# A change to a kernel

A Trainium2 kernel in Tile. Each change is traced through the code before it is run; then its result is given, and at the end why.

## The inputs

The reference program's inputs, by name, type and shape:

~~~text
x: float32 [625, 512]
src: int32 [20625]
dst: int32 [20625]
edge_type_2: int32 [20625]
L0_gnn_basis1: float32 [30, 512, 512]
L0_gnn_att1: float32 [2, 30]
L0_gnn_gate_w1: float32 [2, 512, 1]
L0_gnn_root1: float32 [512, 512]
L0_gnn_bias1: float32 [512]
L0_gnn_basis2: float32 [30, 512, 512]
L0_gnn_att2: float32 [2, 30]
L0_gnn_gate_w2: float32 [2, 512, 1]
L0_gnn_root2: float32 [512, 512]
L0_gnn_bias2: float32 [512]
L0_mix_W_qkv: float32 [512, 1536]
L0_mix_W_out: float32 [512, 512]
L0_mix_b_out: float32 [512]
L0_ffn_Wr: float32 [512, 8]
L0_ffn_br: float32 [8]
L0_ffn_W1: float32 [8, 512, 512]
L0_ffn_b1: float32 [8, 512]
L0_ffn_W2: float32 [8, 512, 512]
L0_ffn_b2: float32 [8, 512]
L1_gnn_W1: float32 [512, 128]
L1_gnn_b1: float32 [128]
L1_gnn_a1s: float32 [128]
L1_gnn_a1d: float32 [128]
L1_gnn_Wsk1: float32 [512, 128]
L1_gnn_bsk1: float32 [128]
L1_gnn_g1: float32 [128]
L1_gnn_be1: float32 [128]
L1_gnn_Wh1: float32 [16, 128, 512]
L1_gnn_bh1: float32 [16, 512]
L1_gnn_Wh2: float32 [16, 512, 128]
L1_gnn_bh2: float32 [16, 128]
L1_gnn_Wsk2: float32 [128, 1024]
L1_gnn_bsk2: float32 [1024]
L1_gnn_W2: float32 [128, 1024]
L1_gnn_b2: float32 [1024]
L1_gnn_a2s: float32 [1024]
L1_gnn_a2d: float32 [1024]
L1_gnn_g2: float32 [1024]
L1_gnn_be2: float32 [1024]
L1_gnn_Wsk3: float32 [1024, 512]
L1_gnn_bsk3: float32 [512]
L1_gnn_W3: float32 [1024, 512]
L1_gnn_b3: float32 [512]
L1_gnn_a3s: float32 [512]
L1_gnn_a3d: float32 [512]
L1_gnn_g3: float32 [512]
L1_gnn_be3: float32 [512]
L1_mix_Wq: float32 [512, 512]
L1_mix_Wkv: float32 [1024, 512]
L1_ffn_Wg: float32 [512, 8]
L1_ffn_W1: float32 [8, 512, 128]
L1_ffn_b1: float32 [8, 128]
L1_ffn_W2: float32 [8, 128, 512]
L1_ffn_b2: float32 [8, 512]
~~~

## The kernel

This version passes the check below. Parts that the changes do not touch are left out, as marked.

~~~python
from contextlib import ExitStack
import concourse.bass as bass
import concourse.tile as tile
from concourse import mybir
from concourse.masks import make_identity, make_upper_triangular
from concourse._compat import with_exitstack
F32 = mybir.dt.float32
F16 = mybir.dt.float16
BF = mybir.dt.bfloat16
I32 = mybir.dt.int32
AF = mybir.ActivationFunctionType
OP = mybir.AluOpType
AX = mybir.AxisListType
PSUM = bass.MemoryType.PSUM
N = 625
P = 125
NT = 5
D = 512
KD = 4
NE = 165
ODG = 11
NW = 626
PACK = 4096
GROUP = 28
NB = 30
# ... lines 26 to 31 stand in the diff
def cols(t):
    return slice(t * P, (t + 1) * P)
def ks(k):
    return slice(k * 128, (k + 1) * 128)
@with_exitstack
def kernel_body(ctx: ExitStack, tc: tile.TileContext, A, out: bass.AP):
    nc = tc.nc
    const = ctx.enter_context(tc.tile_pool(name="const", bufs=1))
    w8 = ctx.enter_context(tc.tile_pool(name="w8", bufs=4, side="right"))
    small = ctx.enter_context(tc.tile_pool(name="small", bufs=3))
    x = const.tile([P, NT, D], F32, name="x")
    xv = const.tile([P, NT, 4 * 129], F32, name="xn")
    xn = xv[:, :, :D]
    xnT = const.tile([128, KD, N], F32, name="xnT")
    cnt0 = const.tile([P, NT, N], F32, name="cnt0")
    cnt1 = const.tile([P, NT, N], F32, name="cnt1")
    ident = const.tile([128, 128], F32, name="ident")
    make_identity(nc, ident)
    eps5 = const.tile([128, 1], F32, name="eps5")
# ... lines 51 to 57 stand in the diff
        turn[0] += 1
        if scalar_only[0] or turn[0] % 2:
            nc.scalar.copy(dst, src)
        else:
            nc.vector.tensor_copy(dst, src)
    def load_w(src, name="w"):
        k = src.shape[0] // 128
        t = w8.tile([128, k, src.shape[1]], F32, tag="w", name=name)
        nc.sync.dma_start(t, src.rearrange("(k p) m -> p k m", p=128))
        return t
    def load_small(pool, src, name):
        t = pool.tile(list(src.shape), F32, name=name)
        nc.sync.dma_start(t, src)
        return t
    def load_row(pool, src, name, p=P):
        t = pool.tile([p, src.shape[0]], F32, name=name)
        nc.sync.dma_start(t, src.partition_broadcast(p))
        return t
    def load_row_sum(pool, a, b, name):
        t = load_row(pool, a, name)
        u = load_row(pool, b, name + "_b")
        nc.gpsimd.tensor_add(t, t, u)
        return t
    def layernorm(src, width, dst, g=None, be=None, leaky=False, tiles=range(NT)):
        for t in tiles:
            n = (width + BANK - 1) // BANK
            w = width // n
            st = small.tile([P, n, 6], F32, name="ln_st")
            for i in range(n):
                nc.vector.bn_stats(st[:, i, :], src(t)[:, i * w:(i + 1) * w])
            mv = small.tile([P, 2], F32, name="ln_mv")
            nc.vector.bn_aggr(mv, st)
            sd = small.tile([P, 1], F32, name="ln_sd")
            nc.scalar.activation(sd, mv[:, 1:2], AF.Sqrt, bias=eps5[:P])
            rs = small.tile([P, 1], F32, name="ln_rs")
            nc.vector.reciprocal(rs, sd)
            d = dst(t)
            if g is None:
                nc.vector.tensor_scalar(d, src(t), mv[:, 0:1], rs, op0=OP.subtract, op1=OP.mult)
            else:
                nc.vector.scalar_tensor_tensor(d, src(t), mv[:, 0:1], g, op0=OP.subtract, op1=OP.mult)
                nc.vector.scalar_tensor_tensor(d, d, rs, be, op0=OP.mult, op1=OP.add)
            if leaky:
                nc.vector.scalar_tensor_tensor(d, d, 0.2, d, op0=OP.mult, op1=OP.max)
    def transpose_rows(psum, src, dst, t, k0=0):
        n = src.shape[1] // 128
        pt = psum.tile([128, n, 128], F32, name="ps1")
        for k in range(n):
            nc.tensor.transpose(pt[:, k, :P], src[:, ks(k)], ident[:P, :P])
        evac(dst[:, k0:k0 + n, cols(t)], pt[:, :, :P])
    def mm_nodes(ps, pairs):
        m = pairs[0][0].shape[1]
        for lo, hi in ((0, BANK), (BANK, N)):
            for i, (l, r) in enumerate(pairs):
                nc.tensor.matmul(ps[:m, lo:hi], l, r[:, lo:hi], start=(i == 0),
                                 stop=(i == len(pairs) - 1))
    def mm(ps, pairs):
        for i, (l, r) in enumerate(pairs):
            nc.tensor.matmul(ps, l, r, start=(i == 0), stop=(i == len(pairs) - 1))
    def feature_map(ps, dst, pool, p, **kw):
        n = dst.shape[-1]
# ... lines 119 to 121 left out
        nc.vector.scalar_tensor_tensor(dst, ps, 0.0, e[:p, :n], op0=OP.max, op1=OP.add)
    esrc = ctx.enter_context(ExitStack())
    wpool = esrc.enter_context(tc.tile_pool(name="wmix", bufs=1))
    keep = esrc.enter_context(tc.tile_pool(name="keepA", bufs=2))
    featA = esrc.enter_context(tc.tile_pool(name="featA", bufs=1))
    basis_pool = esrc.enter_context(tc.tile_pool(name="basis", bufs=3))
    stage_pool = esrc.enter_context(tc.tile_pool(name="stage", bufs=2))
    rowsA = esrc.enter_context(tc.tile_pool(name="rowsA", bufs=1))
    adj = ExitStack()
    epool = adj.enter_context(tc.tile_pool(name="edges", bufs=1))
    ohp = adj.enter_context(tc.tile_pool(name="onehot", bufs=9))
    dec = adj.enter_context(tc.tile_pool(name="decode", bufs=1))
    aps = adj.enter_context(tc.tile_pool(name="adj_ps", bufs=1, space=PSUM))
    early2 = adj.enter_context(tc.tile_pool(name="ps2a", bufs=1, space=PSUM))
    early1 = adj.enter_context(tc.tile_pool(name="ps1a", bufs=2, space=PSUM))
    mps = adj.enter_context(tc.tile_pool(name="mix_ps", bufs=2, space=PSUM))
    banks = [early2, early1, lambda: mps.tile([128, D], F32, name="mix")]
    def two_banks():
        return banks[0].tile([128, 2 * BANK], F32, name="ps2")
    def one_bank():
        return banks[1].tile([128, BANK], F32, name="ps1")
    def mix_bank():
        return banks[2]()
    edges_i = epool.tile([P, 3, NE], I32, name="edges_i")
    for i, n in enumerate(("dst", "src", "edge_type_2")):
        for p in (slice(0, 112), slice(112, P)):
            nc.sync.dma_start(edges_i[p, (1, 0, 2)[i], :], A[n].rearrange("(p c) -> p c", p=P)[p])
    for p in (slice(0, 112), slice(112, P)):
# ... lines 150 to 161 left out
    nc.gpsimd.iota(iota_i, pattern=[[1, NW]], base=0, channel_multiplier=0)
    iota = epool.tile([P, NW], F16, name="iota")
# ... lines 164 to 193 left out
    def decode_fields(main, tail):
# ... lines 195 to 197 left out
        mx = dec.tile([P, 2], F32, name="vmax")
# ... lines 199 to 203 left out
        for k in range(10):
            part = dec.tile([P, NW], I32, name="part", bufs=3)
            nc.vector.tensor_scalar(part, vi, 2 * k, 3, op0=OP.arith_shift_right, op1=OP.bitwise_and)
            nc.scalar.activation((cnt1 if k % 2 else cnt0)[:, k // 2, :], part[:, :N], AF.Copy,
                                 accum_out=sums[:, k:k + 1])
# ... lines 209 to 212 left out
    def not_counts(tot):
        ps = one_bank()
        nc.tensor.matmul(ps[:1, :1], ones, tot, start=True, stop=True)
        flag = const.tile([1, 1], I32, name="flag")
        nc.vector.tensor_scalar(flag, ps[:1, :1], float(P * NE), None, op0=OP.not_equal)
        return flag
    def count_any():
        for t in range(NT):
# ... lines 221 to 223 left out
            while c0 < NE:
# ... lines 225 to 227 left out
                for c in range(c0, c1):
                    od = ohp.tile([P, 128], BF, name="od", bufs=1)
                    nc.vector.tensor_scalar(od, iota[:, :128], dt_[:, c:c + 1], None, op0=OP.is_equal)
                    os_ = ohp.tile([P, NW], BF, name="os")
                    nc.vector.tensor_scalar(os_, iota, edges[:, 0, c:c + 1], edges[:, 2, c:c + 1],
                                            op0=OP.is_equal, op1=OP.mult)
                    nc.tensor.matmul(main, od, os_[:, :BANK], start=c == c0, stop=c == c1 - 1)
                    nc.tensor.matmul(tail, od, os_[:, BANK:], start=c == c0, stop=c == c1 - 1)
                vi = dec.tile([P, NW], I32, name="vi")
                nc.scalar.copy(vi[:, :BANK], main[:P])
                nc.scalar.copy(vi[:, BANK:], tail[:P])
                for dst, op, arg in ((cnt1, OP.arith_shift_right, 12), (cnt0, OP.bitwise_and, PACK - 1)):
                    part = dec.tile([P, NW], I32, name="part", bufs=3)
                    nc.vector.tensor_single_scalar(part, vi, arg, op)
                    if c0 == 0:
                        nc.vector.tensor_copy(dst[:, t, :], part[:, :N])
                    else:
                        nc.vector.tensor_add(dst[:, t, :], dst[:, t, :], part[:, :N])
                c0 = c1
    def mix_bases_1(wpool):
        w = wpool.tile([128, 2, KD * D], F32, name="wmix")
        src = A["L0_gnn_basis1"].rearrange("b (i c) o -> i b c o", c=BROWS)
        acc = [None]
        def step(q):
# ... lines 252 to 254 left out
            bt = basis_pool.tile([128, KD, D], F32, name="basis")
            for j in range(4):
                nc.sync.dma_start(bt[:k, j, :], src[i0 + j, b0:b0 + n])
# ... lines 258 to 262 left out
            if g == 1:
                sg = stage_pool.tile([128, D], F32, name="stage")
                nc.scalar.copy(sg, acc[0])
                for j in range(4):
                    k, p0 = (i0 + j) // 16, 8 * ((i0 + j) % 16)
                    nc.gpsimd.dma_start(w[p0:p0 + 8, :, k * D:(k + 1) * D], sg[32 * j:32 * j + 16, :])
        return w, [lambda q=q: step(q) for q in range(32)]
    def mix_bases_2(wpool):
        w = wpool.tile([128, 2, KD * D], F32, name="wmix")
        for b in range(NB):
            bt = basis_pool.tile([128, KD, D], F32, name="basis")
            nc.sync.dma_start(bt, A["L0_gnn_basis2"][b].rearrange("(k p) o -> p k o", p=128))
            bf = bt.rearrange("p k o -> p (k o)")
            for r in range(2):
# ... lines 277 to 279 left out
                else:
                    nc.vector.scalar_tensor_tensor(w[:, r, :], bf, c, w[:, r, :], op0=OP.mult, op1=OP.add)
        return w
    def nodes_tile(pool, name):
        return pool.tile([P, NT, D], F32, tag="a", name=name)
# ... lines 285 to 288 left out
    def key_value_sums(kvb, kphi, v, p):
        ps = one_bank()
        mm(ps[:, :129], [(kphi[:, t, ks(p)], v[:, t, 129 * p:129 * p + 129]) for t in range(NT)])
        for j in range(2):
            h = slice(64 * j, 64 * j + 64)
            nc.vector.tensor_copy(kvb[h, p, h], ps[h, h])
            nc.vector.tensor_copy(kvb[h, p, 128 + j:129 + j], ps[h, 128:129])
    def mixed_values(r, z, qT, kvb, t, times=None):
        ps = two_banks()
        for p in range(4):
            c = BANK * (p // 2) + 130 * (p % 2)
            mm(ps[:P, c:c + 130], [(qT[:, p, cols(t)], kvb[:, p, :])])
# ... lines 301 to 304 left out
        if times:
            nc.vector.tensor_scalar_mul(z, z, times)
        for b in range(2):
            nc.vector.tensor_mul(r[:, 256 * b:256 * b + 256].rearrange("p (i j e) -> p i j e", i=2, j=2),
                                 o[:, b, :, :128].rearrange("p i (j e) -> p i j e", e=64),
                                 z4[:, b, :, :, None].to_broadcast([P, 2, 2, 64]))
# ... lines 311 to 317 stand in the diff
        mm(ps[:P], [(xnT[:, k, cols(t)], wk[:, k, :]) for k in range(KD)])
        feature_map(ps[:P], kphi[:, t, :D], dec, P, tag="part", bufs=3)
    def value(t):
        ps = one_bank()
        mm(ps[:P], [(xnT[:, k, cols(t)], wv[:, k, :]) for k in range(KD)])
        d = ones_column(v[:, t, :])
        nc.scalar.copy(d[:, :, :128], ps[:P].rearrange("p (a b) -> p a b", b=128))
        nc.gpsimd.memset(d[:, :, 128:129], 1.0)
    def query(m):
        ps = two_banks()
        mm_nodes(ps, [(wq[:, k, ks(m)], xnT[:, k, :]) for k in range(KD)])
# ... lines 329 to 336 left out
    for n in BGROUPS:
        k = BROWS * n
        pick = rowsA.tile([NB, 128], F32, name="att_pick")
        nc.vector.tensor_copy(pick[:, :k].rearrange("p (b c) -> p b c", b=n),
                              ident[:NB, b0:b0 + n, None].to_broadcast([NB, n, BROWS]))
        ps = one_bank()
        nc.tensor.matmul(ps[:k, :2], pick[:, :k], attT, start=True, stop=True)
        mask = rowsA.tile([128, BROWS], F32, name="att_mask", bufs=2)
        nc.vector.tensor_reduce(mask[:k], ident[:k, :k].rearrange("p (b c) -> p c b", b=n), AX.X, OP.add)
# ... lines 346 to 349 left out
        att1.append(a)
        b0 += n
    gwp = []
    for i in range(2):
# ... lines 354 to 356 left out
        gwp.append(g)
    strips = rowsA.tile([128, 2], F32, name="strips")
    nc.vector.tensor_reduce(strips, ident.rearrange("p (k c) -> p c k", k=4)[:, 0:2, :], AX.X, OP.add)
    wm1, steps = mix_bases_1(wpool)
    def mix(n=1):
        for step in steps[:n]:
            step()
# ... lines 364 to 368 left out
    layernorm(lambda t: x[:, t, :], D, lambda t: xn[:, t, :])
    count_group(2)
    for t in range(NT):
        transpose_rows(early1, xn[:, t, :], xnT, t)
    for g in range(2, NE // ODG):
# ... lines 374 to 382 left out
        for _ in range(0 if g == 2 else 2 if g in (5, 8) else 1):
# ... lines 384 to 386 left out
    for p in range(4):
        key_value_sums(kvb, kphi, v, p)
        mix(p % 2)
    flag = not_counts(tot)
    in_order.__exit__(None, None, None)
    again = nc.values_load(flag, min_val=0, max_val=1)
    with tc.If(again > 0):
        count_any()
    adj.close()
# ... lines 396 to 401 stand in the diff
    in_order = tc.manual_schedule(engines={mybir.EngineType.PE})
    in_order.__enter__()
    bias1 = load_row(tmpA, A["L0_gnn_bias1"], "bias1")
    root2 = load_w(A["L0_gnn_root2"], "root2")
    wout = load_w(A["L0_mix_W_out"], "wout")
    def gate_sums(psg, layer, t):
        ps = one_bank()
        for k in range(KD):
            nc.tensor.matmul(ps[32 * k:32 * k + 32, :P], gwp[layer - 1][:, k, :], xnT[:, k, cols(t)],
# ... lines 411 to 413 left out
        return lambda: mm(psg[:P, 2 * t:2 * t + 2], [(g, strips)])
# ... lines 415 to 418 left out
    def aggregated(layer, gate, between=lambda: None):
        yT = []
        for r, cnt in ((0, cnt0), (1, cnt1)):
            gx = nodes_tile(act, f"gx{layer}_{r}")
            for t in range(NT):
                nc.scalar.activation(gx[:, t, :], xn[:, t, :], AF.Copy, scale=gate[:, t, r:r + 1])
            y = keep.tile([128, KD, N], F32, tag="a", name=f"yT{layer}_{r}")
            for m in range(KD):
                ps = two_banks()
                mm_nodes(ps, [(gx[:, t, ks(m)], cnt[:, t, :]) for t in range(NT)])
                evac(y[:, m, :], ps[:, :N])
                between()
            yT.append(y)
        return yT
    def dense(ps, pairs, first, last):
        for i, (l, r) in enumerate(pairs):
            nc.tensor.matmul(ps[:P], l, r, start=first and i == 0, stop=last and i == len(pairs) - 1)
    def relation_pairs(yT, wm, t):
        return [(yT[r][:, k, cols(t)], wm[:, r, k * D:(k + 1) * D]) for r in range(2) for k in range(KD)]
    psg = one_bank()
    waiting = None
    for t in range(NT):
        late = gate_sums(psg, 1, t)
        if waiting:
            waiting()
        waiting = late
# ... lines 445 to 448 left out
    waiting = None
    for t in range(NT):
        r = attn[:, t, :]
        z = small.tile([P, 8], F32, name="z")
        mixed_values(r, z, qT, kvb, t)
        if waiting:
            waiting()
        waiting = lambda r=r, t=t: transpose_rows(ps1, r, qT, t)
# ... lines 457 to 461 left out
    for n in ("L0_gnn_bias2", "L0_mix_b_out"):
        row = stage_pool.tile([128, D], F32, name="stage")
# ... lines 464 to 467 left out
    psg = one_bank()
    sums = []
    for t in range(NT):
        ps = one_bank()
        dense(ps, [(xnT[:, k, cols(t)], root[:, k, :]) for k in range(KD)], True, False)
        if t:
            transpose_rows(ps1, xn[:, t - 1, :], xnT, t - 1)
        dense(ps, relation_pairs(yT1, wm1, t), False, True)
        with tc.high_priority(offset=400):
            nc.vector.tensor_add(xn[:, t, :], ps[:P], bias1)
            nc.scalar.activation(xn[:, t, :], xn[:, t, :], AF.Relu)
        if sums:
            sums.pop()()
        if t:
            sums.append(gate_sums(psg, 2, t - 1))
    def own_pairs(t):
        return ([(xnT[:, k, cols(t)], root2[:, k, :]) for k in range(KD)]
                + [(attnT[:, k, cols(t)], wout[:, k, :]) for k in range(KD)])
    begun = {0: one_bank()}
    dense(begun[0], own_pairs(0), True, False)
    transpose_rows(ps1, xn[:, 4, :], xnT, 4)
    begun[1] = one_bank()
# ... lines 490 to 492 left out
    gate = gates_of(psg)
    yT2 = aggregated(2, gate)
    xd = tc.dram_tile([(8 + EXTRA) * 128, D], F32, name="xd")
    yd = tc.dram_tile([(8 + EXTRA) * 128, D], F32, name="yd")
    zero = stage_pool.tile([128, D], F32, name="stage")
# ... lines 498 to 522 stand in the diff
        nc.sync.dma_start(t, w[e].rearrange("(k p) m -> p k m", p=128))
        return t
    def load_expert(i, e):
        pool = w8 if i % 6 < 2 else wexp
# ... lines 527 to 534 stand in the diff
            dense(ps, own_pairs(t), True, False)
        if t > 1:
            routed(t - 2)
        dense(ps, relation_pairs(yT2, wm2, t), False, True)
        with tc.high_priority(offset=400):
            nc.vector.tensor_add(x[:, t, :], x[:, t, :], ps[:P])
            layernorm(lambda t: x[:, t, :], D, lambda t: xn[:, t, :], tiles=[t])
# ... lines 542 to 551 stand in the diff
        for t in range(NT):
            transpose_rows(ps1, xn[:, t, :], xnT, t)
    def softmax8(pool, ps, bias=None):
        lg = pool.tile([P, NT, 8], F32, name="lg")
        if bias is None:
            nc.vector.tensor_copy(lg, ps)
        else:
            nc.vector.tensor_add(lg, ps, bias)
        mx = pool.tile([P, NT], F32, name="mx")
        nc.vector.tensor_reduce(mx, lg, AX.X, OP.max)
        nc.vector.tensor_sub(lg, lg, mx[:, :, None].to_broadcast([P, NT, 8]))
        nc.scalar.activation(lg, lg, AF.Exp)
        sm = pool.tile([P, NT], F32, name="sm")
        nc.vector.tensor_reduce(sm, lg, AX.X, OP.add)
        nc.vector.reciprocal(sm, sm)
        nc.vector.tensor_mul(lg, lg, sm[:, :, None].to_broadcast([P, NT, 8]))
        return lg
    def router(pool, wr, bias=None):
        ps = one_bank()
        for t in range(NT):
            mm(ps[:P, 8 * t:8 * t + 8], [(xnT[:, k, cols(t)], wr[:, 8 * k:8 * k + 8]) for k in range(KD)])
        return softmax8(pool, ps[:P, :8 * NT].rearrange("p (t e) -> p t e", e=8), bias)
    for t in range(NT):
        nc.gpsimd.tensor_add(cnt0[:, t, :], cnt0[:, t, :], cnt1[:, t, :])
# ... lines 576 to 606 stand in the diff
        nc.vector.tensor_scalar(xe, n_e, 128.0, None, op0=OP.is_gt)
        for k in range(2, EXTRA + 1):
            nc.vector.scalar_tensor_tensor(xe, n_e, 128.0 * k, xe, op0=OP.is_gt, op1=OP.add)
        ends = [rows.tile([P, 8], F32, name=f"ends{i}") for i in range(3)]
        cur = xe
        for i, sh in enumerate((1, 2, 4)):
            nc.vector.tensor_copy(ends[i][:, :sh], cur[:, :sh])
            nc.vector.tensor_add(ends[i][:, sh:], cur[:, sh:], cur[:, :8 - sh])
# ... lines 615 to 621 stand in the diff
        pr = rows.tile([P, NT, 8], F32, name="pr")
        nc.vector.tensor_mul(pr, oh, first[:, None, :].to_broadcast([P, NT, 8]))
        nc.vector.tensor_reduce(lo, pr, AX.X, OP.add)
# ... lines 625 to 634 stand in the diff
                                    blocks[:1, :, None].to_broadcast([1, EXTRA, 8]), OP.is_le)
            eid = rows.tile([1, EXTRA], F32, name="eid")
            nc.vector.tensor_reduce(eid, done, AX.X, OP.add)
            eid_i = rows.tile([1, EXTRA], I32, name="eid_i")
            nc.vector.tensor_scalar(eid_i, eid, 7.0, None, op0=OP.min)
            more = rows.tile([1, 1], I32, name="more")
            nc.vector.tensor_scalar(more, cur[:1, 7:8], float(SURE), None, op0=OP.is_gt)
            nc.vector.tensor_sub(lg, lg, mx[:, :, None].to_broadcast([P, NT, 8]))
            nc.scalar.activation(lg, lg, AF.Exp)
            top = rows.tile([P, NT], F32, name="top")
            nc.vector.tensor_reduce(top, lg, AX.X, OP.add)
            nc.vector.reciprocal(top, top)
            return eid_i, more, top
        scatters = []
        for t in range(NT):
            sc = nc.gpsimd.indirect_dma_start(
                out=xd, out_offset=bass.IndirectOffsetOnAxis(ap=slot[:, t:t + 1], axis=0),
                in_=xn[:, t, :], in_offset=None)
            for other in scatters:
                tc.declare_no_dep(sc.ins, other.ins, reason="no slot is used twice")
# ... lines 655 to 667 stand in the diff
                bias = b1[:, 4 * i:4 * i + 4]
                nc.sync.dma_start(brow, A["L0_ffn_b2"][i].partition_broadcast(128))
            else:
                e = nc.values_load(eid_i[:, i - 8:i - 7], engines=(mybir.EngineType.SP,), min_val=0, max_val=7)
                w1, w2 = load_expert(i, e)
                bias = hp.tile([128, 4], F32, name="b1x")
                nc.sync.dma_start(bias, A["L0_ffn_b1"].rearrange("p (e m) -> p e m", m=4)[:, e, :])
# ... lines 675 to 682 stand in the diff
            for m in range(KD):
                mm(ps[:, m, :], [(w1[:, k, ks(m)], xgT[:, k, :]) for k in range(KD)])
            for m in range(KD):
                if m % 2:
                    nc.scalar.activation(hT[:, m, :], ps[:, m, :], AF.Relu, bias=bias[:, m:m + 1])
                else:
                    nc.vector.tensor_scalar(hT[:, m, :], ps[:, m, :], bias[:, m:m + 1], 0.0, op0=OP.add, op1=OP.max)
            def rest():
                ps = two_banks()
# ... lines 692 to 714 stand in the diff
        rows = st.enter_context(tc.tile_pool(name="rowsC", bufs=1))
        gp = st.enter_context(tc.tile_pool(name="gatC", bufs=2))
# ... lines 717 to 726 stand in the diff
                nc.tensor.transpose(ps[:P, t, :P], s[:, t, 0:1].to_broadcast([P, P]), ident[:P, :P])
            sb = gp.tile([P, NT, P], F32, name="s_src", bufs=1)
            nc.scalar.copy(sb, ps[:P, :NT, :P])
            return sb.rearrange("p t q -> p (t q)")
        class Attention:
            def __init__(self, s):
# ... lines 733 to 740 left out
            def tile(self, t):
                sd = self.s[:, t, 1:2]
                w = gp.tile([P, N], F32, name="gat_w")
                m = small.tile([P, 3], F32, name="gat_m")
                nc.vector.tensor_tensor_reduce(out=w, in0=neg[:, t, :], in1=self.sb, op0=OP.add, op1=OP.max,
                                               scale=1.0, scalar=-3.0e38, accum_out=m[:, 0:1])
                e = gp.tile([P, N], F32, name="gat_e")
                nc.scalar.activation(e, w, AF.Identity, bias=sd, scale=1.0)
                leaky(e)
                nc.vector.tensor_scalar(m[:, 1:2], m[:, 0:1], sd, -1.0, op0=OP.add, op1=OP.mult)
                nc.vector.scalar_tensor_tensor(m[:, 2:3], m[:, 1:2], 0.2, m[:, 1:2], op0=OP.mult, op1=OP.min)
                nc.scalar.activation(e, e, AF.Exp, bias=m[:, 2:3])
                nc.vector.tensor_tensor_reduce(out=w, in0=e, in1=cnt[:, t, :], op0=OP.mult, op1=OP.add,
                                               scale=1.0, scalar=0.0, accum_out=self.den[:, t:t + 1])
                pt = two_banks().rearrange("p (t q) -> p t q", q=128)
                fill()
                for j in range(NT):
                    nc.tensor.transpose(pt[:P, j, :P], w[:, cols(j)], ident[:P, :P])
                evac(self.cT[:, :, cols(t)], pt[:P, :NT, :P])
        fillers = []
        def fill(n=1):
            for f in fillers[:n]:
                f()
# ... lines 764 to 770 stand in the diff
            mm(ps[:P], [(xnT[:, k, cols(t)], w_["k"][:, k, :]) for k in range(KD)])
            feature_map(ps[:P], kphi[:, t, :], mt, P)
        def value(t):
            ps = one_bank()
            mm(ps[:P], [(xnT[:, k, cols(t)], w_["v"][:, k, :]) for k in range(KD)])
            v = xv[:, t, :].rearrange("p (a b) -> p a b", b=129)
            nc.scalar.mul(v[:, :, :128], ps[:P].rearrange("p (a b) -> p a b", b=128), 1.0 / N)
            nc.gpsimd.memset(v[:, :, 128:129], 1.0)
        def query(m):
            ps = two_banks()
            mm_nodes(ps, [(w_["q"][:, k, ks(m)], xnT[:, k, :]) for k in range(KD)])
            feature_map(ps[:, :N], qT[:, m, :], mt, 128)
        def kv(p):
            key_value_sums(kvb, kphi, xv, p)
        def mixed(t):
            z = mt.tile([P, 8], F32, name="z")
# ... lines 787 to 807 stand in the diff
        in_order.__enter__()
        with ExitStack() as s1:
            lp = s1.enter_context(tc.tile_pool(name="gat1", bufs=1))
            hp = s1.enter_context(tc.tile_pool(name="heads", bufs=2))
# ... lines 812 to 820 stand in the diff
                nc.vector.tensor_copy(sc1[:, t, :], ps[:P, 256:258])
                nc.scalar.copy(h1[:, t, :], ps[:P, :128])
                nc.vector.tensor_add(sk1[:, t, :], ps[:P, 128:256], bb1)
            key(0)
            fillers += [lambda: (key(1), key(2)), lambda: key(3), lambda: key(4), lambda: value(0), lambda: value(1)]
            att = Attention(sc1)
            value(2)
            for t in range(NT):
                ps = one_bank()
                mm(ps[:P, :128], [(att.cT[:, j, cols(t)], h1[:, j, :]) for j in range(NT)])
                nc.vector.scalar_tensor_tensor(y1[:, t, :], ps[:P, :128], att.rd[:, t:t + 1], sk1[:, t, :],
                                               op0=OP.mult, op1=OP.add)
            layernorm(lambda t: y1[:, t, :], 128, lambda t: y1[:, t, :], g1, be1)
# ... lines 834 to 837 left out
            for t in range(NT):
                transpose_rows(ps1, y1[:, t, :], y1T[:, None, :], t)
            acc = lp.tile([128, N], F32, name="acc")
            def first_half(h):
                hm = feats_tile(hp, "hm")
                for m in range(KD):
                    ps = two_banks()
                    mm_nodes(ps, [(wh[h // 4][0][:, h % 4, ks(m)], y1T)])
                    b = bh1[:, 4 * h + m:4 * h + m + 1]
                    if m % 2:
                        nc.scalar.activation(hm[:, m, :], ps[:, :N], AF.Relu, bias=b)
                    else:
                        nc.vector.tensor_scalar(hm[:, m, :], ps[:, :N], b, 0.0, op0=OP.add, op1=OP.max)
                return hm
            def second_half(h, hm):
                sg = acc if h == 0 else hp.tile([128, N], F32, name="sg")
                for lo, hi in ((0, BANK), (BANK, N)):
                    ps = one_bank()[:, :hi - lo]
                    mm(ps, [(wh[h // 4][1][:, 4 * (h % 4) + m, :], hm[:, m, lo:hi]) for m in range(KD)])
                    nc.scalar.activation(sg[:, lo:hi], ps, AF.Sigmoid, bias=bh2[:, h:h + 1])
# ... lines 858 to 861 left out
            for h in range(16):
                if h % 4 == 0:
                    wh1 = w8.tile([128, 4, 512], F32, tag="w", name="wh1")
                    nc.sync.dma_start(wh1, A["L1_gnn_Wh1"][h:h + 4].rearrange("h p k -> p h k"))
                    wh2 = w8.tile([128, 16, 128], F32, tag="w", name="wh2")
                    nc.sync.dma_start(wh2, A["L1_gnn_Wh2"].rearrange("h (k p) d -> p (h k) d", p=128)
                                      [:, 4 * h:4 * h + 16, :])
                    wh.append((wh1, wh2))
# ... lines 870 to 875 left out
            nc.vector.scalar_tensor_tensor(y1T, acc, 1.0 / 16.0, y1T, op0=OP.mult, op1=OP.mult)
        with ExitStack() as s2:
            lp = s2.enter_context(tc.tile_pool(name="gat2", bufs=1))
            wl2 = w8.tile([128, 2, 1024], F32, tag="w", name="wl2")
            for i, n in enumerate(("L1_gnn_W2", "L1_gnn_Wsk2")):
                nc.sync.dma_start(wl2[:, i, :], A[n])
            wa2 = rows.tile([128, 2], F32, name="wa2")
            for i, n in enumerate(("L1_gnn_a2s", "L1_gnn_a2d")):
                a2 = gp.tile([128, 1024], F32, name="a_row", bufs=1)
                nc.sync.dma_start(a2, A[n].partition_broadcast(128))
                weight_dot(wa2[:, i:i + 1], wl2[:, 0, :], a2)
# ... lines 887 to 890 left out
            with tc.tile_pool(name="rows2", bufs=1) as rp:
                y2 = rp.tile([P, NT, 1024], F32, name="y2")
                bb2 = load_row(rp, A["L1_gnn_b2"], "bb2")
                bsk2 = gp.tile([128, 1024], F32, name="a_row", bufs=1)
                nc.sync.dma_start(bsk2[:P], A["L1_gnn_bsk2"].partition_broadcast(P))
                nc.gpsimd.tensor_add(bb2, bb2, bsk2[:P])
                ps = one_bank()
                nc.tensor.transpose(ps[:, :16], gb, ident[:16, :16])
# ... lines 899 to 902 left out
                ps = one_bank()
                for t in range(NT):
                    mm(ps[:P, 2 * t:2 * t + 2], [(y1T[:, cols(t)], wa2)])
                nc.vector.tensor_copy(sc2.rearrange("p t i -> p (t i)"), ps[:P, :2 * NT])
                def skip(t):
                    for c in range(2):
                        ps = one_bank()
                        mm(ps[:P], [(y1T[:, cols(t)], wl2[:, 1, c * BANK:(c + 1) * BANK])])
                        o = y2[:, t, c * BANK:(c + 1) * BANK]
                        nc.vector.tensor_add(o, ps[:P], bb2[:, c * BANK:(c + 1) * BANK])
                def nodes_again():
                    for lo, hi in ((0, 3), (3, NT)):
                        ps = one_bank().rearrange("p (t q) -> p t q", q=128)
                        for t in range(lo, hi):
                            nc.tensor.transpose(ps[:P, t - lo, :], y1T[:, cols(t)], ident)
# ... lines 918 to 946 left out
                def columns(t):
                    for c in range(2):
                        pt = one_bank().rearrange("p (k q) -> p k q", q=128)
# ... lines 950 to 990 left out
            logits = one_bank()
# ... lines 992 to 1007 left out
    with ExitStack() as st:
        rows = st.enter_context(tc.tile_pool(name="rowsE", bufs=1))
        hp = st.enter_context(tc.tile_pool(name="hD", bufs=2))
        b1 = load_small(rows, A["L1_ffn_b1"], "fb1")
# ... lines 1012 to 1048 left out
        ps = one_bank()
# ... lines 1050 to 1052 left out
        first = hidden(0)
# ... lines 1054 to 1115 left out
~~~

## The check

Each version is built for the chip and then run in the instruction-level simulator with its race detector on. The run must end, and the outputs must be finite and agree with the reference within bounds. A version can fail by a data race, a semaphore race, a deadlock, NaN or inf, wrong values, a read of memory that it has not written, or a refusal by the build. The simulator fills memory that was never written with NaN and refuses most reads of bytes that still belong to an earlier tile. Tile gives a tile its slot at its first write; tiles of one tag take their slots in the order in which the code first writes them, while other ready work may be reordered; a deadlock over slots is found when the kernel is built.

## Change 1, to the kernel above

~~~diff
--- before.py
+++ after.py
@@ -26,6 +26,7 @@
 BGROUPS = (15, 15)
 BROWS = 8
 EXTRA = 4
+NEAR = 2
 SURE = 2
 BANK = 512
 NEG_BIG = -1.0e30
@@ -51,7 +52,6 @@
     nc.gpsimd.memset(eps5, 1e-5)
     ones = const.tile([P, 1], F32, name="ones")
     nc.gpsimd.memset(ones, 1.0)
-    route = ctx.enter_context(tc.tile_pool(name="route", bufs=1))
     turn = [0]
     scalar_only = [True]
     def evac(dst, src):
@@ -311,7 +311,7 @@
     kphi = keep.tile([P, NT, 516], F32, tag="a", name="kphi")
     v = keep.tile([P, NT, 516], F32, tag="a", name="v")
     qT = featA.tile([128, KD, N], F32, name="qT")
-    kvb = featA.tile([128, 4, 130], F32, name="kvb")
+    kvb = const.tile([128, 4, 130], F32, name="kvb")
     nc.gpsimd.memset(kvb, 0.0)
     def key(t):
         ps = one_bank()
@@ -396,6 +396,7 @@
     ps2 = ctx.enter_context(tc.tile_pool(name="ps2", bufs=2, space=PSUM))
     ps1 = ctx.enter_context(tc.tile_pool(name="ps1", bufs=4, space=PSUM))
     banks[:] = [ps2, ps1, one_bank]
+    lpool = ctx.enter_context(tc.tile_pool(name="late", bufs=1, side="right"))
     wpool2 = esrc.enter_context(tc.tile_pool(name="wmix2", bufs=1))
     act = esrc.enter_context(tc.tile_pool(name="actR", bufs=2))
     tmpA = esrc.enter_context(tc.tile_pool(name="tmpR", bufs=1))
@@ -498,25 +499,25 @@
     nc.gpsimd.memset(zero, 0.0)
     for i in range(8 + EXTRA):
         nc.gpsimd.dma_start(xd[128 * i:128 * i + 128, :], zero)
-    for i in range(8 + SURE, 8 + EXTRA):
+    for i in range(7 + SURE, 8 + EXTRA):
         nc.gpsimd.dma_start(yd[128 * i:128 * i + 128, :], zero)
-    def iota_row(width, step, base, name):
-        ti = route.tile([P, width], I32, name=name + "_i")
+    def iota_row(width, step, base, name, pool=lpool):
+        ti = pool.tile([P, width], I32, name=name + "_i")
         nc.gpsimd.iota(ti, pattern=[[step, width]], base=base, channel_multiplier=0)
-        tf = route.tile([P, width], F32, name=name)
+        tf = pool.tile([P, width], F32, name=name)
         nc.vector.tensor_copy(tf, ti)
         return tf
     down = iota_row(8, -1, 8, "down")
-    first = iota_row(8, 128, 0, "first")
+    first = iota_row(8, 128, -1, "first")
     blocks = iota_row(EXTRA, 1, 0, "blocks")
-    before = route.tile([P, P], F32, name="before")
-    make_upper_triangular(nc, before, val=1.0, diag=False)
-    allp = route.tile([P, P], F32, name="allp")
+    before = lpool.tile([P, P], F32, name="before")
+    make_upper_triangular(nc, before, val=1.0, diag=True)
+    allp = lpool.tile([P, P], F32, name="allp")
     nc.gpsimd.memset(allp, 1.0)
-    wr = load_small(route, A["L0_ffn_Wr"], "wr")
-    b1 = load_small(route, A["L0_ffn_b1"], "b1")
-    br = load_row(route, A["L0_ffn_br"], "br")
-    past = route.tile([P, NT + 1, 8], F32, name="past")
+    wr = load_small(lpool, A["L0_ffn_Wr"], "wr")
+    b1 = load_small(lpool, A["L0_ffn_b1"], "b1")
+    br = load_row(lpool, A["L0_ffn_br"], "br")
+    past = lpool.tile([P, NT + 1, 8], F32, name="past")
     nc.gpsimd.memset(past[:, 0, :], 0.0)
     def expert(w, e, name, pool):
         t = pool.tile([128, KD, D], F32, tag="w", name=name)
@@ -527,8 +528,25 @@
         return expert(A["L0_ffn_W1"], e, "w1e", pool), expert(A["L0_ffn_W2"], e, "w2e", pool)
     weights = [load_expert(0, 0)]
     logits = [one_bank()]
+    lg = lpool.tile([P, NT, 8], F32, name="lg")
+    mx = lpool.tile([P, NT], F32, name="mx")
+    oh = lpool.tile([P, NT, 8], F32, name="oh")
+    pick = lpool.tile([P, NT], F32, name="pick")
     def routed(t):
-        mm(logits[0][:P, 8 * t:8 * t + 8], [(xnT[:, k, cols(t)], wr[:, 8 * k:8 * k + 8]) for k in range(KD)])
+        if t == NT - 1:
+            logits.append(one_bank())
+        mm(logits[-1][:P, 8 * t:8 * t + 8], [(xnT[:, k, cols(t)], wr[:, 8 * k:8 * k + 8]) for k in range(KD)])
+    def chosen(ps, lo, hi):
+        n, ts = hi - lo, slice(lo, hi)
+        nc.vector.tensor_add(lg[:, ts, :], ps[:P, 8 * lo:8 * hi].rearrange("p (t e) -> p t e", e=8),
+                             br[:, None, :].to_broadcast([P, n, 8]))
+        nc.vector.tensor_reduce(mx[:, ts], lg[:, ts, :], AX.X, OP.max)
+        nc.vector.tensor_tensor(oh[:, ts, :], lg[:, ts, :], mx[:, ts, None].to_broadcast([P, n, 8]), OP.is_equal)
+        nc.vector.tensor_mul(oh[:, ts, :], oh[:, ts, :], down[:, None, :].to_broadcast([P, n, 8]))
+        nc.vector.tensor_reduce(pick[:, ts], oh[:, ts, :], AX.X, OP.max)
+        nc.vector.tensor_tensor(oh[:, ts, :], oh[:, ts, :], pick[:, ts, None].to_broadcast([P, n, 8]), OP.is_equal)
+        for t in range(lo, hi):
+            nc.vector.tensor_add(past[:, t + 1, :], past[:, t, :], oh[:, t, :])
     for t in range(NT):
         ps = begun[t] if t in begun else one_bank()
         if t not in begun:
@@ -542,10 +560,24 @@
         if t:
             transpose_rows(ps1, xn[:, t - 1, :], xnT, t - 1)
     routed(NT - 2)
+    chosen(logits[0], 0, NT - 1)
     transpose_rows(ps1, xn[:, NT - 1, :], xnT, NT - 1)
     routed(NT - 1)
+    chosen(logits[1], NT - 1, NT)
     in_order.__exit__(None, None, None)
     esrc.close()
+    lpool2 = ctx.enter_context(tc.tile_pool(name="late2", bufs=1, side="right"))
+    up = iota_row(128, 1, 1, "up", lpool2)
+    row_i = lpool2.tile([128, 1], I32, name="row_i")
+    nc.gpsimd.iota(row_i, pattern=[[0, 1]], base=128 * (7 + SURE), channel_multiplier=1)
+    last_row = lpool2.tile([128, 1], F32, name="last_row")
+    nc.vector.tensor_copy(last_row, row_i)
+    a1 = [load_row(lpool2, A[n], n[-3:], 128) for n in ("L1_gnn_a1s", "L1_gnn_a1d")]
+    bb1 = load_row_sum(lpool2, A["L1_gnn_b1"], A["L1_gnn_bsk1"], "bb1")
+    g1 = load_row(lpool2, A["L1_gnn_g1"], "g1")
+    be1 = load_row(lpool2, A["L1_gnn_be1"], "be1")
+    bh1 = load_small(lpool2, A["L1_gnn_bh1"], "bh1")
+    bh2 = load_small(lpool2, A["L1_gnn_bh2"], "bh2")
     scalar_only[0] = False
     def norm_and_transpose():
         layernorm(lambda t: x[:, t, :], D, lambda t: xn[:, t, :])
@@ -576,31 +608,30 @@
         nc.gpsimd.tensor_add(cnt0[:, t, cols(t)], cnt0[:, t, cols(t)], ident[:P, :P])
         nc.vector.tensor_scalar(cnt1[:, t, :], cnt0[:, t, :], 0.0, NEG_BIG, op0=OP.is_equal, op1=OP.mult)
     cnt, neg = cnt0, cnt1
+    def weight_dot(dst, w, a):
+        junk = lpool2.tile([128, 1024], BF, name="junk")
+        nc.vector.scalar_tensor_tensor(junk[:w.shape[0], :w.shape[1]], w, 1.0, a, op0=OP.mult, op1=OP.mult,
+                                       accum_out=dst)
     with ExitStack() as st:
         rows = st.enter_context(tc.tile_pool(name="rowsB", bufs=1))
         wexp = st.enter_context(tc.tile_pool(name="wexp", bufs=8))
         hp = st.enter_context(tc.tile_pool(name="hB", bufs=3))
         weights += [load_expert(i, i) for i in (1, 2)]
-        lg = rows.tile([P, NT, 8], F32, name="lg")
-        nc.vector.tensor_add(lg, logits[0][:P, :8 * NT].rearrange("p (t e) -> p t e", e=8),
-                             br[:, None, :].to_broadcast([P, NT, 8]))
-        mx = rows.tile([P, NT], F32, name="mx")
-        nc.vector.tensor_reduce(mx, lg, AX.X, OP.max)
-        oh = rows.tile([P, NT, 8], F32, name="oh")
-        nc.vector.tensor_tensor(oh, lg, mx[:, :, None].to_broadcast([P, NT, 8]), OP.is_equal)
-        nc.vector.tensor_mul(oh, oh, down[:, None, :].to_broadcast([P, NT, 8]))
-        pick = rows.tile([P, NT], F32, name="pick")
-        nc.vector.tensor_reduce(pick, oh, AX.X, OP.max)
-        nc.vector.tensor_tensor(oh, oh, pick[:, :, None].to_broadcast([P, NT, 8]), OP.is_equal)
-        for t in range(NT):
-            nc.vector.tensor_add(past[:, t + 1, :], past[:, t, :], oh[:, t, :])
         ps = one_bank()
-        mm(ps[:P, 40:48], [(allp, past[:, NT, :])])
         mm(ps[:P, 0:40], [(before, oh.rearrange("p t e -> p (t e)")),
                           (allp, past[:, :NT, :].rearrange("p t e -> p (t e)"))])
-        n_e = ps[:P, 40:48]
+        pse = one_bank()
+        mm(pse[:P, :8], [(allp, past[:, NT, :])])
+        n_e = pse[:P, :8]
         rk = rows.tile([P, NT, 8], F32, name="rk")
         nc.vector.tensor_mul(rk, oh, ps[:P, 0:40].rearrange("p (t e) -> p t e", e=8))
+        near = []
+        def one_hot(e):
+            sel = hp.tile([128, NT, 128], F32, tag="sel", name="sel", bufs=NEAR)[:P]
+            nc.vector.tensor_tensor(sel, up[:, None, :].to_broadcast([P, NT, 128]),
+                                    rk[:, :, e:e + 1].to_broadcast([P, NT, 128]), OP.is_equal)
+            near.append(sel)
+        one_hot(0)
         rank = rows.tile([P, NT], F32, name="rank")
         nc.vector.tensor_reduce(rank, rk, AX.X, OP.add)
         xe = rows.tile([P, 8], F32, name="xe")
@@ -615,7 +646,7 @@
             cur = ends[i]
         start = rows.tile([P, 8], F32, name="start")
         nc.vector.tensor_sub(start, cur, xe)
-        nc.vector.tensor_scalar(start, start, 128.0, 896.0, op0=OP.mult, op1=OP.add)
+        nc.vector.tensor_scalar(start, start, 128.0, 895.0, op0=OP.mult, op1=OP.add)
         nc.vector.tensor_sub(start, start, first)
         lo = rows.tile([P, NT], F32, name="lo")
         hi = rows.tile([P, NT], F32, name="hi")
@@ -625,10 +656,12 @@
         pr2 = rows.tile([P, NT, 8], F32, name="pr2")
         nc.vector.tensor_mul(pr2, oh, start[:, None, :].to_broadcast([P, NT, 8]))
         nc.vector.tensor_reduce(hi, pr2, AX.X, OP.add)
-        nc.vector.scalar_tensor_tensor(hi, rank, 128.0, hi, op0=OP.is_ge, op1=OP.mult)
+        nc.vector.scalar_tensor_tensor(hi, rank, 128.0, hi, op0=OP.is_gt, op1=OP.mult)
         nc.vector.tensor_add(lo, lo, rank)
         slot = rows.tile([P, NT], I32, name="slot")
         nc.vector.tensor_add(slot, lo, hi)
+        for e in range(1, NEAR):
+            one_hot(e)
         def choices():
             done = rows.tile([1, EXTRA, 8], F32, name="done")
             nc.vector.tensor_tensor(done, cur[:1, None, :].to_broadcast([1, EXTRA, 8]),
@@ -655,13 +688,12 @@
             scatters.append(sc)
         eid_i, more, top = choices()
         def gathered(i):
-            t = hp.tile([128, D], F32, name="xg", bufs=8 + SURE)
+            t = hp.tile([128, D], F32, name="xg", tag="xg", bufs=8 + SURE - NEAR)
             nc.sync.dma_start(t, xd[128 * i:128 * i + 128, :])
             return t
-        xg = [gathered(i) for i in range(8 + SURE)]
+        xg = [None] * NEAR + [gathered(i) for i in range(NEAR, 8 + SURE)]
         weights += [load_expert(i, i) for i in (3, 4, 5)]
         def block(i):
-            src = xg[i] if i < 8 + SURE else gathered(i)
             brow = hp.tile([128, D], F32, name="b2row", bufs=2)
             if i < 8:
                 w1, w2 = weights[i] if i < 6 else load_expert(i, i)
@@ -675,8 +707,13 @@
                 nc.sync.dma_start(brow, A["L0_ffn_b2"][e].partition_broadcast(128))
             xgT = hp.tile([128, KD, 128], F32, name="xgT")
             pt = one_bank().rearrange("p (k q) -> p k q", q=128)
-            for k in range(KD):
-                nc.tensor.transpose(pt[:, k, :], src[:, ks(k)], ident)
+            if i < NEAR:
+                for k in range(KD):
+                    mm(pt[:, k, :], [(xn[:, t, ks(k)], near[i][:, t, :]) for t in range(NT)])
+            else:
+                src = xg[i] if i < 8 + SURE else gathered(i)
+                for k in range(KD):
+                    nc.tensor.transpose(pt[:, k, :], src[:, ks(k)], ident)
             nc.scalar.copy(xgT, pt)
             hT = hp.tile([128, KD, 128], F32, name="hTe")
             ps = one_bank().rearrange("p (k q) -> p k q", q=128)
@@ -692,23 +729,55 @@
                 mm(ps[:, :D], [(hT[:, k, :], w2[:, k, :]) for k in range(KD)])
                 ye = hp.tile([128, D], F32, name="ye")
                 nc.vector.tensor_add(ye, ps[:, :D], brow)
-                (nc.sync if i == 7 + SURE else nc.gpsimd).dma_start(yd[128 * i:128 * i + 128, :], ye)
+                if i == 7 + SURE:
+                    return ye
+                (nc.sync if i > 7 + SURE else nc.gpsimd).dma_start(yd[128 * i:128 * i + 128, :], ye)
             return rest
+        wl1 = []
+        def scores():
+            w = w8.tile([128, KD, 258], F32, tag="w", name="wl1")
+            for i, n in enumerate(("L1_gnn_W1", "L1_gnn_Wsk1")):
+                nc.sync.dma_start(w[:, :, 128 * i:128 * i + 128], A[n].rearrange("(k p) m -> p k m", p=128))
+            for k in range(KD):
+                for i in range(2):
+                    weight_dot(w[:, k, 256 + i:257 + i], w[:, k, :128], a1[i])
+            wl1.append(w)
+        def last_rows():
+            sf = rows.tile([P, NT], F32, name="sf")
+            nc.vector.tensor_add(sf, lo, hi)
+            ps = two_banks().rearrange("p (t q) -> p t q", q=128)
+            for t in range(NT):
+                nc.tensor.transpose(ps[:, t, :P], sf[:, t:t + 1].to_broadcast([P, 128]), ident[:P, :P])
+            sel = hp.tile([128, NT, 128], F32, tag="sel", name="sel_last", bufs=NEAR)[:, :, :P]
+            nc.vector.tensor_scalar(sel, ps[:, :NT, :P], last_row, None, op0=OP.is_equal)
+            return sel
         rest = block(0)
         for i in range(1, 8 + SURE):
+            if i == 4:
+                sel_last = last_rows()
+            if i == 7 + SURE:
+                scores()
             after = block(i)
             rest()
             rest = after
-        rest()
         full = nc.values_load(more, min_val=0, max_val=1)
         with tc.If(full > 0):
             for i in range(8 + SURE, 8 + EXTRA):
                 block(i)()
+        yg = [hp.tile([128, D], F32, tag="xg", name="yg", bufs=8 + SURE - NEAR)[:P] for _ in range(NT)]
         for t in range(NT):
-            yg = hp.tile([P, D], F32, name="yg", bufs=NT)
-            nc.gpsimd.indirect_dma_start(out=yg, out_offset=None, in_=yd,
+            nc.gpsimd.indirect_dma_start(out=yg[t], out_offset=None, in_=yd,
                                          in_offset=bass.IndirectOffsetOnAxis(ap=slot[:, t:t + 1], axis=0))
-            nc.vector.scalar_tensor_tensor(x[:, t, :], yg, top[:, t:t + 1], x[:, t, :], op0=OP.mult, op1=OP.add)
+        ye = rest()
+        for t in range(NT):
+            ps = one_bank()
+            mm(ps[:P], [(sel_last[:, t, :], ye)])
+            nc.vector.scalar_tensor_tensor(x[:, t, :], ps[:P], top[:, t:t + 1], x[:, t, :], op0=OP.mult, op1=OP.add)
+        for t in range(NT):
+            nc.vector.scalar_tensor_tensor(x[:, t, :], yg[t], top[:, t:t + 1], x[:, t, :], op0=OP.mult, op1=OP.add)
+            layernorm(lambda t: x[:, t, :], D, lambda t: xn[:, t, :], tiles=[t])
+            transpose_rows(ps1, xn[:, t, :], xnT, t)
+        wl1 = wl1[0]
     def leaky(v):
         nc.vector.scalar_tensor_tensor(v, v, 0.2, v, op0=OP.mult, op1=OP.max)
     with ExitStack() as st:
@@ -717,10 +786,6 @@
         g1p = st.enter_context(tc.tile_pool(name="gat1C", bufs=1))
         mp = st.enter_context(tc.tile_pool(name="mixC", bufs=1))
         mt = st.enter_context(tc.tile_pool(name="mixCt", bufs=2))
-        def weight_dot(dst, w, a):
-            junk = gp.tile([128, 1024], BF, name="junk", bufs=1)
-            nc.vector.scalar_tensor_tensor(junk[:w.shape[0], :w.shape[1]], w, 1.0, a, op0=OP.mult, op1=OP.mult,
-                                           accum_out=dst)
         def source_row(s):
             ps = two_banks().rearrange("p (t q) -> p t q", q=128)
             for t in range(NT):
@@ -764,7 +829,6 @@
             del fillers[:n]
         kphi = nodes_tile(mp, "kphi1")
         qT = mp.tile([128, KD, N], F32, name="qT1")
-        kvb = mp.tile([128, 4, 130], F32, name="kvb1")
         w_ = {}
         def key(t):
             ps = one_bank()
@@ -787,21 +851,8 @@
             r = mt.tile([128, N], F32, name="fm")[:P, :D]
             mixed_values(r, z, qT, kvb, t, float(N))
             nc.vector.tensor_add(x[:, t, :], x[:, t, :], r)
-        wl1 = w8.tile([128, KD, 258], F32, tag="w", name="wl1")
-        for i, n in enumerate(("L1_gnn_W1", "L1_gnn_Wsk1")):
-            nc.sync.dma_start(wl1[:, :, 128 * i:128 * i + 128], A[n].rearrange("(k p) m -> p k m", p=128))
-        a1 = [load_row(rows, A[n], n[-3:], 128) for n in ("L1_gnn_a1s", "L1_gnn_a1d")]
         w_["k"] = load_w(A["L1_mix_WkvT"][:, 0:512], "wk1")
         w_["v"] = load_w(A["L1_mix_WkvT"][:, 512:1024], "wv1")
-        for k in range(KD):
-            for i in range(2):
-                weight_dot(wl1[:, k, 256 + i:257 + i], wl1[:, k, :128], a1[i])
-        bb1 = load_row_sum(rows, A["L1_gnn_b1"], A["L1_gnn_bsk1"], "bb1")
-        g1 = load_row(rows, A["L1_gnn_g1"], "g1")
-        be1 = load_row(rows, A["L1_gnn_be1"], "be1")
-        bh1 = load_small(rows, A["L1_gnn_bh1"], "bh1")
-        bh2 = load_small(rows, A["L1_gnn_bh2"], "bh2")
-        nc.gpsimd.memset(kvb, 0.0)
         y1 = g1p.tile([P, NT, 128], F32, name="y1")
         y1T = g1p.tile([128, N], F32, name="y1T")
         in_order = tc.manual_schedule(engines={mybir.EngineType.PE})
@@ -812,9 +863,6 @@
             h1 = lp.tile([P, NT, 128], F32, name="h1")
             sk1 = lp.tile([P, NT, 128], F32, name="sk1")
             sc1 = lp.tile([P, NT, 2], F32, name="sc1")
-            for t in range(NT):
-                layernorm(lambda t: x[:, t, :], D, lambda t: xn[:, t, :], tiles=[t])
-                transpose_rows(ps1, xn[:, t, :], xnT, t)
             for t in range(NT):
                 ps = one_bank()
                 mm(ps[:P, :258], [(xnT[:, k, cols(t)], wl1[:, k, :]) for k in range(KD)])
~~~

### Trace

1. Hunks in order.
- `NEAR = 2`: new constant.
- Pool `route` removed.
- `kvb` moves from `featA` to `const`, [128,4,130] f32.
- New right-side pool `lpool` ("late"), opened after `adj.close()`.
- `yd` zeroing now covers blocks 9 to 11; `first` base -1; `before` includes the diagonal; routing constants move to `lpool`.
- `lg`, `mx`, `oh`, `pick` in `lpool`; `routed(4)` takes a second `ps1` tile; `chosen` is new.
- `chosen` is called twice; `lpool2` holds `up`, `last_row` and layer-1 rows.
- `weight_dot` moves up; `n_e` gets tile `pse`; `one_hot` with tag "sel", bufs 2.
- 896 becomes 895; `is_ge` becomes `is_gt`; `one_hot(1)`.
- Tag "xg" has bufs 8; `xg[0]`, `xg[1]` are None.
- Blocks 0 and 1 build `xgT` by one-hot matmuls.
- Block 9 returns `ye`; `scores`, `last_rows`; `yg` on tag "xg"; layernorm and transpose move here.
- Removed: old `weight_dot`, `kvb1`, its memset, old loads, old layernorm loop.

2. Slot arithmetic. Is the rank shift consistent? With `diag=True`, rank runs from 1. `lo = 128e - 1 + rank`: rank 1 gives 128e, rank 128 gives 128e+127. With s = `cur - xe`, `start = 128s + 895 - (128e - 1)`. For rank 129, `is_gt` 128 holds and slot = 128e - 1 + 129 + 128s + 896 - 128e = 1024 + 128s, row 0 of block 8+s. The old form gave 128e + 128 + 128s + 896 - 128e, the same row. Slots are unchanged.

3. `one_hot`. `rk = oh * rank` is 0 off the chosen expert; `up` holds 1..128, so 0 and ranks above 128 match nothing. Column j is rank j+1, slot 128e+j. `mm(pt[:, k, :], xn[:, t, ks(k)], near[i][:, t, :])`: lhsT [125,128], rhs [125,128], out [feature, slot], the layout the transpose gave. Empty columns are 0, as zeroed `xd` rows were. The four groups run one after another; each `start` clears bits, not data (the Trainium skill, "PSUM — Partial Sum Buffer"), and finished groups are not added to again. `xn` is not rewritten until the final loop. Both DVE inputs start at partition 0.

4. `ps1` slots (4) in the layer-2 loop. `begun[0]`, `begun[1]` hold two until t=0 and t=1 finish. `logits[0]` is first written at `routed(0)` in t=2. In t=3: `ps`, `logits[0]`, a transpose tile, three live. `logits[0]` is last read by `chosen(logits[0], 0, 4)`, columns 0:32, all written by `routed(0..3)`. `logits[1]` is written at 32:40 and read at `8*4:8*5`. `logits[-1]` is `logits[0]` for t<4. `past[:, 0]` is memset, `past[:, t+1]` follows in order. Neither `chosen` waits on a later PE instruction, so the manual PE order forms no cycle.

5. `pse` lives until the `xe` lines, all DVE before `block(0)`. `ps` is released by the `rk` multiply. Block tiles find free slots.

6. Tag "sel", 2 slots. First writes in code order: `near[0]`, `near[1]`, `sel_last`. `near[0]` is released by block 0's matmuls, traced before `last_rows()` at i=4. `sel_last` reads `ps[:, :5, :125]`, all written: each transpose has input [125,128] and output [128,125]; t=4 sits at columns 512:637, inside bank 1. The broadcast operand has the form `source_row` uses, with 128 columns; step 0 on a later dim stays in the partition. `sel_last[p,t,q]` is 1 when slot equals 1152+p, block 9, matching `base=128*(7+SURE)`.

7. Tag "xg", 8 slots. `gathered(2..9)` fills all 8, each released by its block's transposes. Inside the `If`, `gathered(10)`, `gathered(11)` need slots; blocks 2 to 9 were traced earlier, so they are free. Five `yg` follow, shape [128,D] as before. No cycle.

8. The deferred `rest()` of block 9 now crosses the `If`. It holds `hT(9)` (bufs 3), `brow(9)` (bufs 2), `w2(9)`. Inside, `block(10)()` takes the other `brow` slot, freed by `rest(8)`, and releases it at its own add before `brow(11)` needs it. `hT`: 9, 10, 11 fit in three. Weights: `i % 6 < 2` gives `w8` for 0, 1, 6, 7 and `wexp` for 2 to 5 and 8 to 11. `wexp` has 8 slots: `w2(9)` held, four for 10 and 11, the rest released. Enough.

9. `w8`, 4 slots. Order: w(0), w(1) fill four, w(6) follows block 0, w(7) block 1, then `wl1` at i=9. `rest(6)` was traced at i=7, so a slot is free. `wl1` size 4·258·4 = 4128 bytes, below 8 KiB. It stays live into layer 1 with `wk1`, `wv1`, as the old order did. SP queue stalls on that slot wait only on earlier PE work. `a1` rows are [128,128] against `w[:, k, :128]`, loaded before use.

10. `yd` reads. Blocks 0 to 8 are written by `rest`, 9 to 11 by the zero DMA, 10 and 11 again in the `If`. The gather reads a fully written tensor, ordered by Tile on the `dram_tile`. A token in block 9 gathers 0 and gets `sel_last.T @ ye` times `top`; any other token gets 0 from the matmul, which needs `ye` finite on all 128 rows. Those come from zeroed or scattered `xd` rows and an expert index clamped to 7, so finite. Output [125,512] fills one bank.

11. `kvb` without the second memset. `key_value_sums` writes `kvb[h, p, h]` and column `128+j` only; the same positions are overwritten in layer 1, and the off-diagonal zeros come from the first `nc.gpsimd.memset(kvb, 0.0)` on the now persistent tile. The removed memset and layernorm carried only dependencies that Tile redraws on the same tiles.

12. Pool order and space. Right side opens `w8`, `late`, `late2` on `ctx` and closes in reverse; left-side `esrc.close()` is unaffected. Expert phase change: `xg` 20 to 16 KiB, `yg` -10 KiB, `sel` +5 KiB, `kvb` +2080 bytes, `late2` about 8 KiB: net about +1 KiB. Edge phase: +2080 for `kvb` in `const`, -2080 in `featA`, `route` gone. Layer 1: `kvb1` and `junk` move, `late` gains about 0.5 KiB and `up` 1 KiB. The totals depend on lines left out and cannot be formed.

13. Whether later left-out code uses `lo`, `hi` or `wl1` differently is not shown; `wl1 = wl1[0]` is in `kernel_body` scope and `scores` only appends before it.

14. Weighing. No certain fault follows from the printed lines. Remaining risks are SBUF space in layer 1 or the expert phase, then tiles held across the `If`. The riskiest new access is the `yg` gather of block 9 rows, closed by `for i in range(7 + SURE, 8 + EXTRA)` zeroing `yd`. The forecast is a pass.

Verdict before the run: it passes the check (chance of passing: 70 in 100).

### Result

The version deadlocked.

~~~text
DeadlockException: Deadlock detected!
Tile wh2_9075 (needed by I-9076, InstDMACopy from kernel.py::915) is waiting for a slot of tag 'w' of pool 'w8' (bufs=4); all of that tag's slots are held by wh1_9073, wk1_8733, wl1_8388, wv1_8735.
Tile b2row_8477 (needed by I-8476, BassTileConditionalBlock from kernel.py::764) is waiting for a slot of tag 'b2row' (without tag= or offset=, a tile's tag is its name) of pool 'hB' (bufs=2); only 1 of that tag's slots is held (by b2row_8407), but this control-flow block can't start until as many are free as its body uses.
If the tiles on a line above must be live at the same time, raise bufs= for their tag or give some of them another tag.
  line 1160, in kernel: with _tile.TileContext(nc) as tc:
~~~

## Trying a fix

The If (I-8476) wants slots of tag `b2row` in pool `hB`, which has bufs=2; one is held by b2row_8407, block 9's `brow`. Its body runs `block(10)()` and `block(11)()`, each writing a `brow`, and the block starts only with both slots free. The change removed the `rest()` before `full` and calls it as `ye = rest()` behind the If, where block 9's `ye` takes its slot after those that blocks 10 and 11 write in the body, so the reader that releases block 9's row waits on the If, and the If on it. Step 8 counted slots inside the body one after another and missed this. The `w8` line likely follows: wl1, wk1 and wv1 serve layer 1, behind the same If. With the body as it stands, the repair must leave two slots of `b2row` free before the If. Running `rest()` there adds no bytes, while bufs=3 would add 2 KiB per partition to an unknown total.

~~~diff
--- before.py
+++ after.py
@@ -761,4 +761,5 @@
             rest()
             rest = after
+        ye = rest()
         full = nc.values_load(more, min_val=0, max_val=1)
         with tc.If(full > 0):
@@ -769,5 +770,4 @@
             nc.gpsimd.indirect_dma_start(out=yg[t], out_offset=None, in_=yd,
                                          in_offset=bass.IndirectOffsetOnAxis(ap=slot[:, t:t + 1], axis=0))
-        ye = rest()
         for t in range(NT):
             ps = one_bank()
~~~

Block 9's `brow`, `hT` and `w2` are now released before the If. What crosses it is `ye`: that tag has three slots, one held and two for blocks 10 and 11, an exact fit. `sel_last` also crosses, on a tag the body does not use. `ye` still goes straight to the selection matmuls, without `yd`. No tile grows. A space total or another fault that the deadlock hid remains the main risk; a pass is more likely. Chance of passing: 82 in 100.

The patched version passed the check.

The run confirms that `ye = rest()` before `full` removes the deadlock and that the outputs agree; it does not test the chain suggested for the `w8` line on its own, and the patched version was not run on a chip. The patch cures the fault for the check. It gives up deferring block 9's `rest()` past the `If` and the issue of the gathers; `bufs=3` on `b2row`, which would keep that order, is untested.

## Why change 1 failed

The rule comes from the message: a conditional body starts only when as many slots of a tag are free as the body uses. The two rows of blocks 10 and 11 use both slots of `b2row`, so the one free slot is not enough, even though the body could have used it for the two rows in turn. Before the change, `rest()` above `full = nc.values_load(...)` ran `nc.vector.tensor_add(ye, ps[:, :D], brow)` for block 9 ahead of the `If`, so no row tile from outside was held there. The build's slot allocator stops the kernel.

On a chip. The build stops while the instructions are being ordered, so no program exists and nothing reaches a chip.

The trace in hindsight. Step 8 reached the right tiles and closed wrongly: "`block(10)()` takes the other `brow` slot, freed by `rest(8)`, and releases it at its own add before `brow(11)` needs it." It assumed, unchecked, that the `If` could start with one slot of `b2row` free, its two rows using that slot in turn.

The same sum of held and body tiles passes for `hTe` (1 + 2 of 3) and `wexp` (at most 2 + 4 of 8); of the three tags that step 8 weighed, `b2row` was the one that relied on reuse. In the patched version `ye` takes the place of `hTe` with the same sum.

Step 14 listed "tiles held across the `If`" as a remaining risk but ranked it below space. Step 12's "`late2` about 8 KiB" is high: with 128-wide rows it is likely near 6.4 KiB, so the step's "net about +1 KiB" for the expert phase likely comes out slightly below zero. Neither figure has a bearing on the result. Step 7's "shape [128,D] as before" does not hold for `yg`, whose removed line allocated `[P, D]`; the bytes per partition are the same, so this is harmless too.

To carry over. When a change moves a tile's last reader from before a `tc.If` to after it, add, per tag, the tiles held across the block to the slots its body uses and compare the sum with `bufs`. A body can use no more slots than `bufs`: `count_any()` runs inside an `If` and writes a new `od` for every column with `bufs=1`, so reuse inside a body is allowed. What reuse does not do is let the body start while an outside tile holds one of the slots that it uses, if that tile is released only after the block.
